# A change to a kernel

A Trainium2 kernel in raw Bass. Each change is traced through the code before it is run; then its result is given, and at the end why.

## The inputs

From the reference program:

~~~python
kernel_name = 'mk_decoder_preln_d1_seqx_r4_3c2e36'
~~~

The reference program's inputs, by name, type and shape:

~~~text
x: float32 [8, 256, 512]
ctx_2048: float32 [8, 256, 512]
mask_BxSx4224_bf0: bool [8, 256, 1056]
L0_attn_w_qkv: float32 [512, 1536]
L0_attn_w_out: float32 [512, 512]
L0_xattn_wq: float32 [512, 512]
L0_xattn_wk: float32 [512, 512]
L0_xattn_wv: float32 [512, 512]
L0_xattn_wo: float32 [512, 512]
L0_ffn_wg: float32 [512, 8]
L0_ffn_W: float32 [8, 512, 512]
L0_ffn_b: float32 [8, 512]
~~~

## The kernel

This version passes the check below. Parts that the changes do not touch are left out, as marked.

~~~python
from contextlib import ExitStack
import concourse.bass as bass
from concourse import mybir
F32 = mybir.dt.float32
F32R = mybir.dt.float32r
BF16 = mybir.dt.bfloat16
I32 = mybir.dt.int32
U32 = mybir.dt.uint32
ALU = mybir.AluOpType
ACT = mybir.ActivationFunctionType
AX = mybir.AxisListType
P = 128
B, S, D = 8, 256, 512
DC = D // P
TB = S // P
NT = B * TB
H, HD = 16, 32
HG = P // HD
G = H // HG
E = 8
STAGED = 3
# ... lines 22 to 24 left out
def free_ap(ap, offset, dims):
    return bass.AP(tensor=ap.tensor, offset=ap.offset + offset, ap=[list(ap.ap[0])] + dims)
# ... lines 27 to 32 left out
def three_pass(pe_matmul, out, lhs, rhs, first=True, last=True):
    (lh, ll), (rh, rl) = lhs, rhs
    steps = [(a, b) for a, b in zip(lh, rh)] + [(a, b) for a, b in zip(lh, rl)] + [(a, b) for a, b in zip(ll, rh)]
# ... lines 36 to 38 left out
def self_attention(nc, ident, x, w_qkv, w_out, x1, xin, xr, x1_out, x1_last_out, x1_first_in, stage, stage_in, next_weights):
    scale = float(HD) ** -0.5
    GH = G // 2
    HEAD_IN = 16 * 3
    NPROB, NPT = 4, 4
    STRIP = 352
    V_AT = {0: 0, 3: 128, 1: 192, 2: 288}
    with ExitStack() as cx:
        sb = lambda n, s, d=F32: cx.enter_context(nc.sbuf_tensor(n, s, d))
        ps = lambda n, s: cx.enter_context(nc.psum_tensor(n, s, F32))
        sem = lambda n: cx.enter_context(nc.semaphore(n))
# ... lines 50 to 74 left out
        consts, tick, tick_sp = sem("a_consts"), sem("a_tick"), sem("a_tick_sp")
        w_split_hi, w_split, wo_split = sem("w_split_hi"), sem("w_split"), sem("wo_split")
        ln_dve, ln_rstd, xn_ready = sem("a_ln_dve"), sem("a_ln_rstd"), sem("a_xn_ready")
        job_done, job_hi, job_ev = sem("a_job_done"), sem("a_job_hi"), sem("a_job_ev")
        stacked = [[sem(f"stacked_{half}_{j}") for j in range(HG)] for half in range(2)]
        s_done, mx_done, ex_done = sem("s_done"), sem("mx_done"), sem("ex_done")
# ... lines 81 to 84 left out
        SLOTS = {0: ["q3"], 2: ["k3"], 4: ["w0"], 5: ["w1", "X0"], 6: ["X1"], 7: ["y0"], 8: ["y1"], 9: ["q0"], 10: ["k0"],
                 11: ["q1", "k1"], 12: ["u0"], 13: ["u1"], 14: ["q2"], 15: ["k2"]}
        OWN, LATE = ("q3", "k3", "w0", "w1"), ("y0", "y1")
        ORDER = [j for s in sorted(SLOTS) for j in SLOTS[s]]
        PROLOGUE = ["X0", "X1", "q0", "k0", "q1", "k1", "q2", "k2", "u0", "u1"]
# ... lines 90 to 92 left out
        T_LAG, LO_LAG, RINV_LAG, AV_LAG, R_LAG, ON_LAG, OT_LAG = 2, 3, 3, 4, 5, 6, 7
        LO_JOB_LAG = 1
# ... lines 95 to 102 left out
        def number(j, n):
# ... lines 104 to 110 left out
        def hi_at(j, n):
            if isinstance(n, int) and n < 0:
                return PROLOGUE.index(j)
            order = [i for i in ORDER if has(i, n) and i not in LATE]
            return len(PROLOGUE) + n * HI_JOBS + order.index(j)
        def bank(j, n):
            return job_ps[(job_at(j, n) if isinstance(n, int) else len(PROLOGUE) - len(LATE) + number(j, n)) % 2]
# ... lines 118 to 152 left out
        def parts_of(j, n):
# ... lines 154 to 157 left out
            if j[0] in "uw":
                first = 0 if j[0] == "u" else GH * STRIP
# ... lines 160 to 166 left out
            at = lambda part: qk[:, i // GH, w + part, i % GH, :]
# ... lines 168 to 206 left out
        def _(pool):
# ... lines 208 to 211 left out
            nc.gpsimd.affine_select(out=ident[:], in_=ident[:], compare_op=ALU.not_equal, fill=1.0, base=0,
                                    pattern=[[-1, P]], channel_multiplier=1).then_inc(consts, 1)
            nc.gpsimd.affine_select(out=mask[:, P:], in_=mask[:, P:], compare_op=ALU.is_ge, fill=NEG, base=0,
                                    pattern=[[-1, P]], channel_multiplier=1).then_inc(consts, 1)
# ... lines 216 to 246 left out
        CONSTS = 9
        @block.scalar
        def _(act):
# ... lines 250 to 270 left out
            def slot(n, h):
                e = head_at(h, 0, n)
                if e is not None:
                    g, j = divmod(e, HG)
                    act.wait_ge(mx_done, n * H + h + 1)
                    for q, cols in ((0, slice(0, P)), (1, slice(P, 3 * P))):
                        a = nc.scalar.activation(prob[:, e % NPROB, cols], prob[:, e % NPROB, cols], ACT.Exp, scale=-1.0,
                                                 bias=nmax[:, e, q:q + 1], accum_out=rsum[:, g, q, j:j + 1])
# ... lines 279 to 307 left out
        def _(pe):
# ... lines 309 to 322 left out
            def slot(n, h):
# ... lines 324 to 343 left out
                if a is not None:
# ... lines 345 to 353 left out
                    at = g * STRIP + V_AT[j] - HD * j
# ... lines 355 to 379 left out
        def _(dve):
# ... lines 381 to 416 left out
            def slot(n, h):
                before = h - LO_JOB_LAG
# ... lines 419 to 450 left out
                if g is not None:
                    dve.wait_ge(ot_hi_done, groups_before(h, OT_LAG, n) + 1)
                    nc.vector.tensor_tensor(ot_lo[:, g, :], o_sb, ot_hi[:, g, :].bitcast(F32),
                                            ALU.subtract).then_inc(ot_done, 1)
                g = group_at(h, RINV_LAG, n)
                if g is not None:
                    before = groups_before(h, RINV_LAG, n)
                    dve.wait_ge(ex_done, before * HG + HG)
                    nc.vector.reciprocal(rinv8[:, g, :, :], rsum[:, g, :, :]).then_inc(rinv8_done, 1)
                    dve.wait_ge(rinv8_done, before + 1)
                    wait(dve, ot_done, before)
# ... lines 462 to 468 left out
            for h in range(H):
                slot(0, h)
            with dve.Fori(1, B - 1) as n:
                for h in range(H):
                    slot(n, h)
            for h in range(H):
# ... lines 475 to 481 stand in the diff
    KC = KEYS // P
    with ExitStack() as cx:
        sb = lambda n, s, d=F32: cx.enter_context(nc.sbuf_tensor("b_" + n, s, d))
        sem = lambda n: cx.enter_context(nc.semaphore("b_" + n))
        raw = stage + [sb("raw_o", [P, DC, D])]
        wt_hi = {n: sb(f"w{n}t_hi", [P, DC, D], F32R) for n in "qkvo"}
        wt_lo = {n: sb(f"w{n}t_lo", [P, DC, D], F32R) for n in "qkvo"}
        wg_sb = sb("wg", [P, DC, E])
# ... lines 490 to 492 left out
        xt_hi, xt_lo = sb("xt_hi", [P, DC, S], F32R), sb("xt_lo", [P, DC, S], F32R)
        qt_hi, qt_lo = sb("qt_hi", [P, DC, S], F32R), sb("qt_lo", [P, DC, S], F32R)
        kt_hi, kt_lo = sb("kt_hi", [P, DC, KEYS], F32R), sb("kt_lo", [P, DC, KEYS], F32R)
        v_hi, v_lo = sb("v_hi", [P, KC, D], F32R), sb("v_lo", [P, KC, D], F32R)
        smax, nmax, rsum, rinv = sb("smax", [P, TB]), sb("nmax", [P, TB]), sb("rsum", [P, TB]), sb("rinv", [P, TB])
        prob = sb("prob", [P, TB, KEYS])
# ... lines 499 to 509 stand in the diff
        c_hi, c_split = sem("c_hi"), sem("c_split")
        max_done, mx_done, ex_done, rinv_done = sem("max_done"), sem("mx_done"), sem("ex_done"), sem("rinv_done")
        ORDER = ("X0 X1 s0 s1 C0 C1 q0 q1 p0 p1 q2 q3 o0 o1 o2 o3 k0 y0 y1 k1 k2 k3 v0 Y0 Y1 v1 l0 l1").split()
        FRONT = "XCqkv"
        LAST = [j for j in ORDER if j[0] not in FRONT]
        PROLOGUE = ("wq0 wq1 wq2 wq3 wk0 wk1 X0 X1 wk2 wk3 q0 q1 C0 C1 q2 q3 wv0 wv1 k0 k1 wv2 wv3 k2 k3 wo0 v0 wo1 v1 "
# ... lines 516 to 518 left out
        def order(n):
            return ORDER if not isinstance(n, int) or n < B - 1 else LAST
        def count(j, n, kind):
            if isinstance(n, int) and n < 0:
                return kind(PROLOGUE).index(j)
            return len(kind(PROLOGUE)) + n * len(kind(ORDER)) + kind(order(n)).index(j)
# ... lines 525 to 530 stand in the diff
            return ring[(len(PROLOGUE) + order(n).index(j)) % RING]
        assert len(ORDER) % RING == 0
        def parts_of(j, n):
            b, i = bank(j, n), int(j[-1])
            toks = slice(i * P, (i + 1) * P)
            chunked = b[:, :].rearrange("p (c n) -> p c n", c=DC)
            return {"w": lambda: (wt_hi[j[1]][:, i, :], wt_lo[j[1]][:, i, :], b[:, :]),
# ... lines 538 to 540 left out
                    "k": lambda: (kt_hi[:, i, S:], kt_lo[:, i, S:], b[:, 0:S]),
                    "v": lambda: (v_hi[:, TB + i, :], v_lo[:, TB + i, :], b[:, :]),
                    "p": lambda: (pt_hi[:, 2 * i:2 * i + 2, :], pt_lo[:, 2 * i:2 * i + 2, :],
                                  b[:, :].rearrange("p (c n) -> p c n", c=2)),
                    "o": lambda: (ot_hi[:, i, :], ot_lo[:, i, :], b[:, 0:S])}[j[0]]()
        block = cx.enter_context(nc.Block())
        @block.sync
# ... lines 548 to 553 stand in the diff
            sp.wait_ge(x1_last_out, 16)
            sp.dma_start(xr[:], batch_rows(x1, 0)).then_inc(xr_in, 16)
            sp.dma_start(wg_sb[:], chunks(wg)).then_inc(wg_in, 16)
            sp.wait_ge(xn_ready, TB)
            sp.dma_start(xin[:], batch_rows(x1, 1)).then_inc(x_in, 16)
            sp.wait_ge(c_split, 1)
            sp.wait_ge(job_done, done_at("C1", -1))
            sp.dma_start(cin[:], batch_rows(ctx, 1)).then_inc(c_in, 16)
            for i, n in enumerate("qkv"):
                sp.wait_ge(job_done, done_at(f"w{n}3", -1))
                sp.dma_start(stage[i][:], w[i].rearrange("(c p) h -> p c h", p=P)).then_inc(expert_in[i], 16)
            def batch(n, more, load):
                if load:
                    sp.wait_ge(xn_ready, (n + 2) * TB)
                    sp.dma_start(xin[:], batch_rows(x1, n + 2)).then_inc(x_in, 16)
                    sp.wait_ge(c_split, n + 2)
                    sp.wait_ge(job_done, done_at("C1", n))
                    sp.dma_start(cin[:], batch_rows(ctx, n + 2)).then_inc(c_in, 16)
                sp.wait_ge(job_ev, ev_at("y1", n))
                sp.dma_start(batch_rows(x2n[:, 0:D], n), x2_sb[:]).then_inc(x2_out, 16)
                if more:
                    sp.dma_start(xr[:], batch_rows(x1, n + 1)).then_inc(xr_in, 16)
                sp.wait_ge(xn3_ready, (n + 1) * TB)
                sp.dma_start(batch_rows(x2n[:, D:], n), xn3_sb[:]).then_inc(xn3_out, 16)
# ... lines 578 to 583 left out
        def _(pool):
            nc.gpsimd.memset(expo[:], -0.5).then_inc(consts, 1)
            pool.wait_ge(consts, 1)
            def rstd_ln2(k):
                pool.wait_ge(ln_dve, k * 5 + 5)
                nc.gpsimd.tensor_tensor(rstd[:, 0, :], veps[:, 0, :], expo[:], ALU.pow).then_inc(ln_rstd, 1)
# ... lines 590 to 602 stand in the diff
                act.wait_ge(job_done, done_at(j, n))
                hi, _, src = parts_of(j, n)
                nc.scalar.copy(hi, src).then_inc(job_hi, 1)
# ... lines 606 to 612 left out
            def batch(n):
                for j in order(n):
                    if j[0] == "s":
                        q = int(j[1])
                        act.wait_ge(mx_done, n * TB + q + 1)
                        nc.scalar.activation(prob[:, q, :], bank(j, n)[:, :], ACT.Exp, scale=scale,
# ... lines 619 to 624 stand in the diff
            with act.Fori(1, B - 1) as n:
                batch(n)
            batch(B - 1)
        @block.tensor
        def _(pe):
            def wait_bank(j, n):
                if isinstance(n, int) and n < 0:
                    before, of = PROLOGUE.index(j) - RING, -1
# ... lines 633 to 635 left out
                else:
                    before = order(n).index(j) - RING
# ... lines 638 to 643 left out
                if last[0] == "s":
                    pe.wait_ge(ex_done, of * TB + int(last[1]) + 1)
                else:
                    pe.wait_ge(job_ev, ev_at(last, of))
            def job(j, n):
# ... lines 649 to 688 left out
                elif j[0] == "p":
                    pe.wait_ge(ex_done, (n + 1) * TB)
# ... lines 691 to 694 left out
                elif j[0] == "o":
                    if i == 0:
                        pe.wait_ge(job_ev, ev_at("p1", n))
# ... lines 698 to 702 left out
                elif j[0] == "y":
                    if i == 0:
                        pe.wait_ge(job_ev, ev_at("o3", n))
# ... lines 706 to 708 left out
                else:
                    if i == 0:
                        pe.wait_ge(job_ev, ev_at("Y1", n))
                    for c in chunks:
                        m = nc.tensor.matmul(b[:, 0:E], xt3[:, c, toks], wg_sb[:, c, :], start=c == 0, stop=c == DC - 1)
                m.then_inc(job_done, 1)
# ... lines 715 to 723 stand in the diff
            batch(B - 1)
        @block.vector
        def _(dve):
            def norm_stats(which, k, src, done):
                for t in range(TB):
                    nc.vector.bn_stats(stats[:, which, t, :], src[:, t, :]).then_inc(done, 1)
                for t in range(TB):
                    dve.wait_ge(done, k * 5 + 1 + t)
                    dve.sem_inc(tick, 1)
                    nc.vector.bn_aggr(mv[:, which, t, :], stats[:, which, t, :]).then_inc(done, 1)
                dve.wait_ge(done, k * 5 + 4)
                nc.vector.tensor_scalar(veps[:, which, :], mv[:, which, :, 1], EPS, None, ALU.add).then_inc(done, 1)
            def norm_apply(which, dst, src, ready):
                for t in range(TB):
                    nc.vector.tensor_scalar(dst[:, t, :], src[:, t, :], mv[:, which, t, 0:1], rstd[:, which, t:t + 1],
                                            ALU.subtract, ALU.mult).then_inc(ready, 1)
            def ln2_stats(k):
                if isinstance(k, int) and k == 0:
                    dve.wait_ge(x1_first_in, 16)
                else:
                    dve.wait_ge(x_in, k * 16)
                dve.sem_inc(tick, 1)
# ... lines 746 to 769 left out
            def batch(n):
                for j in order(n):
                    if j[0] == "s":
                        q = int(j[1])
                        dve.wait_ge(job_done, done_at(j, n))
                        dve.sem_inc(tick, 1)
                        nc.vector.tensor_reduce(smax[:, q:q + 1], bank(j, n)[:, :], AX.X, ALU.max).then_inc(max_done, 1)
# ... lines 777 to 779 left out
                    elif j[0] == "y":
# ... lines 781 to 786 left out
                        nc.vector.scalar_tensor_tensor(x2_sb[:, i, :], bank(j, n)[:, :], rinv[:, i:i + 1], xr[:, i, :],
                                                       ALU.mult, ALU.add).then_inc(job_ev, 1)
                    elif j[0] == "Y":
                        dve.wait_ge(job_done, done_at(j, n))
                        nc.vector.tensor_copy(xt3[:, :, int(j[1]) * P:(int(j[1]) + 1) * P],
# ... lines 792 to 801 stand in the diff
                        nc.vector.reciprocal(rinv[:], rsum[:]).then_inc(rinv_done, 1)
                    if j == "y1":
                        dve.wait_ge(job_ev, ev_at("y1", n))
                        dve.sem_inc(tick, 1)
                        norm_stats(1, n, x2_sb, ln3_dve)
                    if j == ("k1" if order(n) is ORDER else "y1"):
                        wait(dve, xn3_out, 16 * n)
                        dve.wait_ge(ln3_rstd, n + 1)
# ... lines 810 to 821 stand in the diff
    BEHIND = 5
    RX = 6
    FIRST = 5
    YB = 3
    RING = 7
# ... lines 827 to 833 stand in the diff
        wt_hi, wt_lo = sb("wt_hi", [P, DC, E * D], F32R), sb("wt_lo", [P, DC, E * D], F32R)
# ... lines 835 to 881 stand in the diff
        def turn(i, k):
            return i + k // RX
        def column(t, i, k, c):
            return t[:, k, c:c + 1] if isinstance(i, int) else t[:, bass.ds(i * RX + k, 1), c]
        @block.sync
        def _(sp):
            for e in range(E):
# ... lines 889 to 930 stand in the diff
            def gather(i, k):
                m = number_of(i, k)
                pool.wait_ge(gather_no_done, m + 1)
                pool.sem_inc(tick_pool, 1)
                pool.indirect_dma_start(rows(k, slice(0, 2 * D)), None, x2n,
                                        bass.IndirectOffsetOnAxis(ap=gather_no[:, k % RX, :], axis=0),
                                        bounds_check=N - 1, oob_is_err=False).then_inc(rows_in[k % RX], 16)
            def scatter(i, k):
# ... lines 939 to 941 left out
                pool.sem_inc(tick_pool, 1)
                pool.indirect_dma_start(out, bass.IndirectOffsetOnAxis(ap=scatter_no[:, k % RX, :], axis=0),
                                        y_sb[:, k % YB, :], None, bounds_check=N - 1, oob_is_err=False)\
                    .then_inc(out_done[k % RX], 16)
            def step(i, k):
# ... lines 947 to 949 left out
            blocks_loop(pool, step)
            for m in range(BLOCKS - BEHIND, BLOCKS):
                scatter(0, m)
            for k in range(BLOCKS - RX, BLOCKS):
# ... lines 954 to 974 stand in the diff
                m = number_of(i, k)
                act.wait_ge(t_done, m + 1)
                nc.scalar.copy(xt_hi[:, k % 2, :], t_ps[k % 2][:, :]).then_inc(xt_hi_done, 1)
                gather_numbers(i, k + AHEAD)
                if k >= 1:
                    scatter_numbers(i, k - 1)
            blocks_loop(act, step)
            scatter_numbers(0, BLOCKS - 1)
        @block.tensor
        def _(pe):
            def w_job(i):
# ... lines 986 to 990 left out
                for o in range(DC):
                    m = nc.tensor.transpose(ring[i % RING][:, o * P:(o + 1) * P],
                                            stage[e % STAGED][:, o, c * P:(c + 1) * P], ident[:])
# ... lines 994 to 1007 stand in the diff
            pe.wait_ge(w_split, W_JOBS)
            def transposes(i, k):
                m = number_of(i, k)
                pe.wait_ge(rows_in[k % RX], (turn(i, k) + 1) * 16)
# ... lines 1012 to 1017 left out
            def product(i, k):
                m = number_of(i, k)
                e = pe.value_load(owner_i[0:1, bass.ds(m, 1)] if not isinstance(m, int) else owner_i[0:1, m:m + 1],
                                  min_val=0, max_val=E - 1)
# ... lines 1022 to 1030 left out
            def step(i, k):
                transposes(i, k)
                if k >= 1:
                    product(i, k - 1)
            blocks_loop(pe, step)
# ... lines 1036 to 1077 stand in the diff
                e, c = divmod(i, DC)
                dve.wait_ge(w_hi_done, i + 1)
                nc.vector.tensor_tensor(wt_lo[:, c, e * D:(e + 1) * D], ring[i % RING][:, :],
                                        wt_hi[:, c, e * D:(e + 1) * D].bitcast(F32), ALU.subtract).then_inc(w_split, 1)
            dve.wait_ge(bias_in, 16)
            dve.wait_ge(owner_done, 1)
            def finish(i, k):
                m = number_of(i, k)
                e = dve.value_load(owner_i[0:1, bass.ds(m, 1)] if not isinstance(m, int) else owner_i[0:1, m:m + 1],
                                   min_val=0, max_val=E - 1)
                if k >= YB:
                    dve.wait_ge(out_done[(k - YB) % RX], (turn(i, k - YB) + 1) * 16)
# ... lines 1090 to 1094 left out
                nc.vector.scalar_tensor_tensor(y_sb[:, k % YB, :], y_sb[:, k % YB, :], gate, rows(k, slice(0, D)),
                                               ALU.mult, ALU.add).then_inc(fin_done, 1)
            def step(i, k):
                m = number_of(i, k)
                dve.wait_ge(xt_hi_done, m + 1)
                nc.vector.tensor_tensor(xt_lo[:, k % 2, :], t_ps[k % 2][:, :], xt_hi[:, k % 2, :].bitcast(F32),
                                        ALU.subtract).then_inc(xt_done, 1)
                if k >= 1:
                    finish(i, k - 1)
            blocks_loop(dve, step)
            finish(0, BLOCKS - 1)
# ... lines 1106 to 1115 stand in the diff
        x1_out, x1_last_out, x2n_out = sem("x1_out"), sem("x1_last_out"), (sem("x2_out"), sem("xn3_out"))
        rows_tensor = lambda n: cx.enter_context(nc.sbuf_tensor(n, [P, TB, D], F32))
        xin, xr = rows_tensor("xin"), rows_tensor("xr")
        x1_first_in = sem("x1_first_in")
        stage_in = [cx.enter_context(nc.semaphore(f"stage_in{i}")) for i in range(STAGED)]
        expert_in = [cx.enter_context(nc.semaphore(f"expert_in{i}")) for i in range(STAGED)]
# ... lines 1122 to 1131 stand in the diff
    import numpy as np
    from concourse.bass_utils import run_bass_kernel_spmd
    rows = lambda t: np.ascontiguousarray(np.asarray(t).reshape(B * S, D))
    arrays = {"x": rows(x), "ctx": rows(ctx_2048), "w_qkv": L0_attn_w_qkv, "w_out": L0_attn_w_out, "wq": L0_xattn_wq,
              "wk": L0_xattn_wk, "wv": L0_xattn_wv, "wo": L0_xattn_wo, "wg": L0_ffn_wg, "w": L0_ffn_W,
              "bias": L0_ffn_b}
# ... lines 1138 to 1145 left out
~~~

## The check

Each version is built for the chip and then run in the instruction-level simulator with its race detector on. The run must end, and the outputs must be finite and agree with the reference within bounds. A version can fail by a data race, a semaphore race, a deadlock, NaN or inf, wrong values, a read of memory that it has not written, or a refusal by the build. The simulator fills memory that was never written with NaN and refuses most reads of bytes that still belong to an earlier tile.

## Change 1, to the kernel above

~~~diff
--- before.py
+++ after.py
@@ -475,7 +475,102 @@
                 slot(B - 1, h)
             for h in range(EPILOGUE_SLOTS):
                 slot(B, h)
-def cross_attention(nc, ident, logits, x1, x1_out, x1_last_out, x1_first_in, ctx, wv, wo, wg, x2n, x2n_out, xin, xr, x2_sb, xn3_sb, stage, stage_in, w, expert_in):
+class Routing:
+    SLOTS_OF = B * S
+    ROWS = E * SLOTS_OF + (E + 3) * P
+    STEPS = 9
+    def __init__(self, nc, cx):
+        sb = lambda n, s, d=F32: cx.enter_context(nc.sbuf_tensor("r_" + n, s, d))
+        sem = lambda n: cx.enter_context(nc.semaphore("r_" + n))
+        self.table = nc.dram_tensor("slots", [self.ROWS, 2], I32).ap()
+        self.logits = sb("logits", [P, TB, E])
+        self.lmax, self.diff, self.eq = sb("lmax", [P, TB]), sb("diff", [P, TB, E]), sb("eq", [P, TB, E])
+        self.ex, self.gsum = sb("ex", [P, TB, E]), sb("gsum", [P, TB])
+        self.rank_i, self.rank = sb("rank_i", [P, E], I32), sb("rank", [P, E])
+        self.best, self.onehot = sb("best", [P, TB]), sb("onehot", [P, TB, E], BF16)
+        self.before, self.ones = sb("before", [P, P], BF16), sb("ones", [P, P], BF16)
+        self.next_i, self.next = sb("next_i", [P, E], I32), sb("next", [P, E])
+        self.place, self.slot, self.slot_i = sb("place", [P, TB, E]), sb("slot", [P, TB]), sb("slot_i", [P, TB], U32)
+        self.entry = sb("entry", [P, TB, 2], I32)
+        self.token = sb("token", [P, TB])
+        self.ranks_ps = cx.enter_context(nc.psum_tensor("r_ranks", [P, TB + 1, E], F32))
+        self.consts, self.token_done, self.entries_in = sem("consts"), sem("token_done"), sem("entries_in")
+        self.step, self.diff_done, self.ex_done = sem("step"), sem("diff_done"), sem("ex_done")
+        self.onehot_done, self.gate_done = sem("onehot_done"), sem("gate_done")
+        self.ranks_done, self.slot_done = sem("ranks_done"), sem("slot_done")
+    CONSTS = 8
+    def constants(self, nc, pool):
+        nc.gpsimd.memset(self.before[:], 1.0).then_inc(self.consts, 1)
+        nc.gpsimd.memset(self.ones[:], 1.0).then_inc(self.consts, 1)
+        nc.gpsimd.iota(self.rank_i[:], pattern=[[-1, E]], base=E, channel_multiplier=0).then_inc(self.consts, 1)
+        nc.gpsimd.iota(self.next_i[:], pattern=[[self.SLOTS_OF, E]], base=0, channel_multiplier=0).then_inc(self.consts, 1)
+        nc.gpsimd.iota(self.entry[:, :, 0], pattern=[[P, TB]], base=0, channel_multiplier=1).then_inc(self.token_done, 1)
+        pool.wait_ge(self.consts, 4)
+        pool.wait_ge(self.token_done, 1)
+        nc.gpsimd.tensor_copy(self.rank[:], self.rank_i[:]).then_inc(self.consts, 1)
+        nc.gpsimd.tensor_copy(self.next[:], self.next_i[:]).then_inc(self.consts, 1)
+        nc.gpsimd.tensor_copy(self.token[:], self.entry[:, :, 0]).then_inc(self.consts, 1)
+        nc.gpsimd.affine_select(out=self.before[:], in_=self.before[:], compare_op=ALU.is_gt, fill=0.0, base=0,
+                                pattern=[[1, P]], channel_multiplier=-1).then_inc(self.consts, 1)
+    def choose(self, nc, dve, n):
+        done = n * self.STEPS
+        over_e = lambda t: free_ap(t, 0, [[1, TB], [0, E]])
+        nc.vector.tensor_reduce(self.lmax[:], self.logits[:], AX.X, ALU.max).then_inc(self.step, 1)
+        dve.wait_ge(self.step, done + 1)
+        nc.vector.tensor_tensor(self.diff[:], self.logits[:], over_e(self.lmax[:]), ALU.subtract).then_inc(self.diff_done, 1)
+        nc.vector.tensor_tensor(self.eq[:], self.logits[:], over_e(self.lmax[:]), ALU.is_equal).then_inc(self.step, 1)
+        dve.wait_ge(self.step, done + 2)
+        nc.vector.tensor_tensor(self.eq[:], self.eq[:], free_ap(self.rank[:], 0, [[0, TB], [1, E]]), ALU.mult)\
+            .then_inc(self.step, 1)
+        dve.wait_ge(self.step, done + 3)
+        nc.vector.tensor_reduce(self.best[:], self.eq[:], AX.X, ALU.max).then_inc(self.step, 1)
+        dve.wait_ge(self.step, done + 4)
+        nc.vector.tensor_tensor(self.onehot[:], self.eq[:], over_e(self.best[:]), ALU.is_equal).then_inc(self.onehot_done, 1)
+        dve.wait_ge(self.ex_done, n + 1)
+        nc.vector.tensor_reduce(self.gsum[:], self.ex[:], AX.X, ALU.add).then_inc(self.step, 1)
+        dve.wait_ge(self.step, done + 5)
+        dve.wait_ge(self.token_done, n + 1)
+        nc.vector.reciprocal(self.entry[:, :, 1].bitcast(F32), self.gsum[:]).then_inc(self.gate_done, 1)
+    def exponentials(self, nc, act, n):
+        act.wait_ge(self.diff_done, n + 1)
+        nc.scalar.activation(self.ex[:], self.diff[:], ACT.Exp).then_inc(self.ex_done, 1)
+    def count(self, nc, pe, n):
+        pe.wait_ge(self.onehot_done, n + 1)
+        out, oh = self.ranks_ps, self.onehot
+        nc.tensor.matmul(out[:, 0, :], self.before[:], oh[:, 0, :], start=True, stop=True)
+        for t in range(TB):
+            nc.tensor.matmul(out[:, t + 1, :], self.ones[:], oh[:, 0, :], start=True, stop=False)
+            m = nc.tensor.matmul(out[:, t + 1, :], (self.before if t + 1 < TB else self.ones)[:], oh[:, 1, :],
+                                 start=False, stop=True)
+        m.then_inc(self.ranks_done, 1)
+    assert TB == 2
+    def place_tokens(self, nc, dve, n):
+        done = n * self.STEPS
+        dve.wait_ge(self.ranks_done, n + 1)
+        nc.vector.tensor_tensor(self.place[:], self.ranks_ps[:, 0:TB, :], free_ap(self.next[:], 0, [[0, TB], [1, E]]),
+                                ALU.add).then_inc(self.step, 1)
+        dve.wait_ge(self.step, done + 6)
+        nc.vector.tensor_tensor(self.place[:], self.place[:], self.onehot[:], ALU.mult).then_inc(self.step, 1)
+        nc.vector.tensor_tensor(self.next[:], self.next[:], self.ranks_ps[:, TB, :], ALU.add).then_inc(self.step, 1)
+        dve.wait_ge(self.step, done + 8)
+        nc.vector.tensor_reduce(self.slot[:], self.place[:], AX.X, ALU.add).then_inc(self.step, 1)
+        dve.wait_ge(self.step, done + 9)
+        nc.vector.tensor_copy(self.slot_i[:], self.slot[:]).then_inc(self.slot_done, 1)
+    def store_entries(self, nc, pool, tick, n, more):
+        pool.wait_ge(self.gate_done, n + 1)
+        pool.wait_ge(self.slot_done, n + 1)
+        pool.sem_inc(tick, 1)
+        for t in range(TB):
+            pool.indirect_dma_start(self.table, bass.IndirectOffsetOnAxis(ap=self.slot_i[:, t:t + 1], axis=0),
+                                    self.entry[:, t, :], None).then_inc(self.entries_in, 16)
+        if more:
+            pool.wait_ge(self.entries_in, (n + 1) * 16 * TB)
+            pool.sem_inc(tick, 1)
+            nc.gpsimd.tensor_scalar(self.token[:], self.token[:], float(S), None, ALU.add).then_inc(self.consts, 1)
+            pool.wait_ge(self.consts, n + self.CONSTS + 1)
+            pool.sem_inc(tick, 1)
+            nc.gpsimd.tensor_copy(self.entry[:, :, 0], self.token[:]).then_inc(self.token_done, 1)
+def cross_attention(nc, ident, routing, x1, x1_out, x1_last_out, x1_first_in, ctx, wv, wo, wg, x2n, x2n_out, xin, xr, x2_sb, xn3_sb, stage, stage_in, w, expert_in):
     scale = float(D) ** -0.5
     RING = 7
     KEYS = 2 * S
@@ -499,11 +594,14 @@
         pt_hi, pt_lo = sb("pt_hi", [P, KC, S], F32R), sb("pt_lo", [P, KC, S], F32R)
         ot_hi, ot_lo = sb("ot_hi", [P, DC, S], F32R), sb("ot_lo", [P, DC, S], F32R)
         xt3 = sb("xt3", [P, DC, S])
+        unused = sb("unused", [P, Routing.ROWS // P, 2], I32)
+        assert Routing.ROWS % P == 0
         ring = [cx.enter_context(nc.psum_tensor(f"b_bank{i}", [P, D], F32)) for i in range(RING)]
         w_in = stage_in + [sem("wo_in")]
         wg_in, x_in, xr_in, c_in = (sem(n) for n in ("wg_in", "x_in", "xr_in", "c_in"))
         x2_out, xn3_out = x2n_out
-        consts, tick = sem("consts"), sem("tick")
+        consts, unused_done, init_in = sem("consts"), sem("unused_done"), sem("init_in")
+        tick, tick_pool = sem("tick"), sem("tick_pool")
         ln_dve, ln_rstd, xn_ready = sem("ln_dve"), sem("ln_rstd"), sem("xn_ready")
         ln3_dve, ln3_rstd, xn3_ready = sem("ln3_dve"), sem("ln3_rstd"), sem("xn3_ready")
         job_done, job_hi, job_ev = sem("job_done"), sem("job_hi"), sem("job_ev")
@@ -525,6 +623,10 @@
         done_at = lambda j, n: count(j, n, list) + 1
         ev_at = lambda j, n: count(j, n, ev_jobs) + 1
         hi_at = lambda j, n: count(j, n, hi_jobs) + 1
+        def has_routing(n):
+            return not isinstance(n, int) or n > 0
+        def route_after(n):
+            return "C1" if order(n) is ORDER else "s1"
         def bank(j, n):
             if isinstance(n, int) and n < 0:
                 return ring[PROLOGUE.index(j) % RING]
@@ -548,6 +650,8 @@
         def _(sp):
             chunks = lambda t: t.rearrange("(c p) n -> p c n", p=P)
             sp.dma_start(cin[:], batch_rows(ctx, 0)).then_inc(c_in, 16)
+            sp.wait_ge(unused_done, 2)
+            sp.dma_start(routing.table.rearrange("(p k) c -> p k c", p=P), unused[:]).then_inc(init_in, 16)
             sp.dma_start(raw[2][:], chunks(wv)).then_inc(w_in[2], 16)
             sp.dma_start(raw[3][:], chunks(wo)).then_inc(w_in[3], 16)
             sp.wait_ge(x1_out, 16 * (B - 1))
@@ -590,13 +694,23 @@
             def rstd_ln3(k):
                 pool.wait_ge(ln3_dve, k * 5 + 5)
                 nc.gpsimd.tensor_tensor(rstd[:, 1, :], veps[:, 1, :], expo[:], ALU.pow).then_inc(ln3_rstd, 1)
+            nc.gpsimd.memset(unused[:], 0).then_inc(unused_done, 1)
+            pool.wait_ge(unused_done, 1)
+            nc.gpsimd.iota(unused[:, :, 0], pattern=[[1, Routing.ROWS // P]], base=B * S, channel_multiplier=Routing.ROWS // P)\
+                .then_inc(unused_done, 1)
             rstd_ln2(0)
+            routing.constants(nc, pool)
             rstd_ln2(1)
-            with pool.Fori(0, B - 2) as n:
+            rstd_ln3(0)
+            rstd_ln2(2)
+            pool.wait_ge(init_in, 16)
+            with pool.Fori(1, B - 2) as n:
+                routing.store_entries(nc, pool, tick_pool, n - 1, True)
                 rstd_ln3(n)
                 rstd_ln2(n + 2)
-            rstd_ln3(B - 2)
-            rstd_ln3(B - 1)
+            for n in (B - 2, B - 1):
+                routing.store_entries(nc, pool, tick_pool, n - 1, True)
+                rstd_ln3(n)
         @block.scalar
         def _(act):
             def hi_part(j, n):
@@ -619,6 +733,8 @@
                                              bias=nmax[:, q:q + 1], accum_out=rsum[:, q:q + 1]).then_inc(ex_done, 1)
                     if j in hi_jobs(order(n)):
                         hi_part(j, n)
+                    if j == route_after(n) and has_routing(n):
+                        routing.exponentials(nc, act, n - 1)
                     if j == "o3" and order(n) is ORDER:
                         ctx_hi(n + 1)
             batch(0)
@@ -715,9 +831,12 @@
             for j in PROLOGUE:
                 job(j, -1)
             pe.wait_ge(wg_in, 16)
+            pe.wait_ge(routing.consts, Routing.CONSTS)
             def batch(n):
                 for j in order(n):
                     job(j, n)
+                    if j == "p1" and has_routing(n):
+                        routing.count(nc, pe, n - 1)
             batch(0)
             with pe.Fori(1, B - 1) as n:
                 batch(n)
@@ -792,10 +911,15 @@
                                               bank(j, n)[:, :].rearrange("p (c n) -> p c n", c=DC)).then_inc(job_ev, 1)
                     elif j[0] == "l":
                         dve.wait_ge(job_done, done_at(j, n))
-                        nc.vector.tensor_copy(logits[:, bass.ds(n * TB + int(j[1]), 1), :],
-                                              bank(j, n)[:, 0:E].unsqueeze(1)).then_inc(job_ev, 1)
+                        nc.vector.tensor_copy(routing.logits[:, int(j[1]), :], bank(j, n)[:, 0:E]).then_inc(job_ev, 1)
                     else:
                         lo_part(j, n)
+                    if j == route_after(n) and has_routing(n):
+                        dve.wait_ge(job_ev, ev_at("l1", n - 1))
+                        dve.sem_inc(tick, 1)
+                        routing.choose(nc, dve, n - 1)
+                    if j == "o0" and has_routing(n):
+                        routing.place_tokens(nc, dve, n - 1)
                     if j == "o3" and order(n) is ORDER:
                         ctx_lo(n + 1)
                     if j == "p1":
@@ -810,12 +934,13 @@
                         norm_apply(1, xn3_sb, x2_sb, xn3_ready)
                     if j in ("k3", "v1") and (not isinstance(n, int) or n < B - 2):
                         (ln2_stats if j == "k3" else ln2_apply)(n + 2)
+            dve.wait_ge(routing.consts, Routing.CONSTS)
             batch(0)
             with dve.Fori(1, B - 2) as n:
                 batch(n)
             batch(B - 2)
             batch(B - 1)
-def mixture_of_experts(nc, ident, logits, x2n, x2n_out, w, bias, table, out, stage, expert_in):
+def mixture_of_experts(nc, ident, routing, x2n, x2n_out, w, bias, out, stage, expert_in):
     N = B * S
     BLOCKS = NT + E - 1
     AHEAD = 4
@@ -827,7 +952,7 @@
     W_JOBS = E * DC
     assert (BLOCKS - FIRST) % RX == 0 and RX % YB == 0 and FIRST > YB and RX > BEHIND
     assert STAGED * DC * D == RX * 2 * D and RX % STAGED == 0
-    TABLE_PARTS = [(0, 4), (4, 12), (12, BLOCKS)]
+    assert E * Routing.SLOTS_OF + (BLOCKS + AHEAD - N // P) * P <= Routing.ROWS
     with ExitStack() as cx:
         sb = lambda n, s, d=F32: cx.enter_context(nc.sbuf_tensor("c_" + n, s, d))
         sem = lambda n: cx.enter_context(nc.semaphore("c_" + n))
@@ -835,47 +960,40 @@
         bias_sb = sb("bias", [P, E * D])
         xt_hi, xt_lo = sb("xt_hi", [P, 2, D], F32R), sb("xt_lo", [P, 2, D], F32R)
         y_sb = sb("y_sb", [P, YB, D])
-        lmax, diff, eq = sb("lmax", [P, NT]), sb("diff", [P, NT, E]), sb("eq", [P, NT, E])
-        ex, gsum = sb("ex", [P, NT, E]), sb("gsum", [P, NT])
-        rank_i, rank = sb("rank_i", [P, E], I32), sb("rank", [P, E])
-        best, onehot = sb("best", [P, NT]), sb("onehot", [P, NT, E], BF16)
-        before, ones = sb("before", [P, P], BF16), sb("ones", [P, P], BF16)
+        upto = sb("upto", [P, E, E])
         full_i, full = sb("full_i", [P, NT], I32), sb("full", [P, NT])
-        upto = sb("upto", [P, E, E])
-        block_i, block_no = sb("block_i", [P, BLOCKS], I32), sb("block_no", [P, BLOCKS])
+        block_i, block_no = sb("block_i", [P, BLOCKS + AHEAD], I32), sb("block_no", [P, BLOCKS + AHEAD])
+        first_i, first = sb("first_i", [P, E], I32), sb("first", [P, E])
         number = sb("number", [P, E])
         over, blocks = sb("over", [P, E, NT]), sb("blocks", [P, E])
-        cum, end, start = sb("cum", [P, E, E]), sb("end", [P, E]), sb("start", [P, E])
-        past, owner, owner_i = sb("past", [P, BLOCKS, E]), sb("owner", [P, BLOCKS]), sb("owner_i", [P, BLOCKS], I32)
-        place, slot, slot_i = sb("place", [P, NT, E]), sb("slot", [P, NT]), sb("slot_i", [P, NT], U32)
-        entry = sb("entry", [P, NT, 2], I32)
-        unused = sb("unused", [P, BLOCKS, 2], I32)
+        cum, end, skip = sb("cum", [P, E, E]), sb("end", [P, E]), sb("skip", [P, E])
+        past, owner = sb("past", [P, BLOCKS + AHEAD, E]), sb("owner", [P, BLOCKS + AHEAD])
+        owner_i = sb("owner_i", [P, BLOCKS + AHEAD], I32)
+        at, at_sum, at_i = sb("at", [P, BLOCKS + AHEAD, E]), sb("at_sum", [P, BLOCKS + AHEAD]), sb("at_i", [P, BLOCKS + AHEAD], I32)
         tab = sb("tab", [P, BLOCKS + AHEAD, 2], I32)
         gather_no, scatter_no = sb("gather_no", [P, RX, 1], U32), sb("scatter_no", [P, RX, 1], U32)
-        route_ps = cx.enter_context(nc.psum_tensor("c_route", [P, 2, NT * E], F32))
         ring = [cx.enter_context(nc.psum_tensor(f"c_bank{i}", [P, D], F32)) for i in range(RING)]
         t_ps, y_ps = ring[0:2], ring[2:4]
-        bias_in, init_in, entries_in = sem("bias_in"), sem("init_in"), sem("entries_in")
+        bias_in = sem("bias_in")
         w_in = expert_in
         rows_in, out_done = [sem(f"rows_in{i}") for i in range(RX)], [sem(f"out_done{i}") for i in range(RX)]
-        tab_in = [sem(f"tab_in{i}") for i in range(len(TABLE_PARTS))]
-        consts, route, diff_done, ex_done = sem("consts"), sem("route"), sem("diff_done"), sem("ex_done")
-        onehot_done, ranks_done, entry_done, slot_done = sem("onehot_done"), sem("ranks_done"), sem("entry_done"), sem("slot_done")
-        owner_done, tick_pool = sem("owner_done"), sem("tick_pool")
+        tab_in = [sem(f"tab_in{i}") for i in range(RX)]
+        consts, route, at_done = sem("consts"), sem("route"), sem("at_done")
+        owner_done, tick_pool, tick_act = sem("owner_done"), sem("tick_pool"), sem("tick_act")
         w_done, w_hi_done, w_split = sem("w_done"), sem("w_hi_done"), sem("w_split")
         gather_no_done, scatter_no_done = sem("gather_no_done"), sem("scatter_no_done")
         t_done, xt_hi_done, xt_done = sem("t_done"), sem("xt_hi_done"), sem("xt_done")
         y_done, bias_done, fin_done = sem("y_done"), sem("bias_done"), sem("fin_done")
         block = cx.enter_context(nc.Block())
-        CONSTS_INIT, CONSTS = 8, 13
+        CONSTS = 9
         def rows(k, columns):
             place, part = divmod(k % RX, RX // STAGED)
             return stage[place][:].rearrange("p c n -> p (c n)")[:, part * 2 * D + columns.start:part * 2 * D + columns.stop]
-        def blocks_loop(engine, step):
-            for k in range(FIRST):
+        def blocks_loop(engine, step, first=FIRST, blocks=BLOCKS):
+            for k in range(first):
                 step(0, k)
-            with engine.Fori(0, (BLOCKS - FIRST) // RX) as i:
-                for k in range(FIRST, FIRST + RX):
+            with engine.Fori(0, (blocks - first) // RX) as i:
+                for k in range(first, first + RX):
                     step(i, k)
         def number_of(i, k):
             return i * RX + k
@@ -889,42 +1007,34 @@
                 if e >= STAGED:
                     sp.wait_ge(w_done, (e - STAGED + 1) * DC)
                     sp.dma_start(stage[e % STAGED][:], w[e].rearrange("(c p) h -> p c h", p=P)).then_inc(w_in[e % STAGED], 16)
-                if e == 0:
-                    sp.wait_ge(consts, CONSTS_INIT)
-                    sp.dma_start(table.rearrange("(j p) c -> p j c", p=P), unused[:]).then_inc(init_in, 16)
-                if e == 1:
-                    sp.dma_start(bias_sb[:], bass.AP(tensor=bias.tensor, offset=bias.offset, ap=[[0, P], [1, E * D]]))\
-                        .then_inc(bias_in, 16)
-            sp.wait_ge(entries_in, 16 * NT)
-            rows_of = table.rearrange("(j p) c -> p j c", p=P)
-            for (a, b), s in zip(TABLE_PARTS, tab_in):
-                sp.dma_start(tab[:, a:b, :], rows_of[:, a:b, :]).then_inc(s, 16)
+            sp.wait_ge(routing.entries_in, 16 * NT)
+            sp.wait_ge(at_done, 1)
+            def entries(i, k):
+                m = number_of(i, k)
+                if k >= RX:
+                    sp.wait_ge(tab_in[k % RX], 16 * turn(i, k))
+                row = sp.value_load(at_i[0:1, m:m + 1] if isinstance(m, int) else at_i[0:1, bass.ds(m, 1)],
+                                    min_val=0, max_val=Routing.ROWS - P)
+                place = tab[:, m, :] if isinstance(m, int) else tab[:, bass.ds(m, 1), :].rearrange("p o c -> p (o c)")
+                sp.dma_start(place, routing.table[bass.ds(row, P), :]).then_inc(tab_in[k % RX], 16)
+            alone = RX + (BLOCKS + AHEAD) % RX
+            blocks_loop(sp, entries, alone, BLOCKS + AHEAD)
+            sp.dma_start(bias_sb[:], bass.AP(tensor=bias.tensor, offset=bias.offset, ap=[[0, P], [1, E * D]]))\
+                .then_inc(bias_in, 16)
         @block.gpsimd
         def _(pool):
-            nc.gpsimd.memset(unused[:], 0).then_inc(consts, 1)
-            pool.wait_ge(consts, 1)
-            nc.gpsimd.iota(unused[:, :, 0], pattern=[[P, BLOCKS]], base=N, channel_multiplier=1).then_inc(consts, 1)
-            nc.gpsimd.iota(rank_i[:], pattern=[[-1, E]], base=E, channel_multiplier=0).then_inc(consts, 1)
-            nc.gpsimd.memset(before[:], 1.0).then_inc(consts, 1)
-            nc.gpsimd.memset(ones[:], 1.0).then_inc(consts, 1)
             nc.gpsimd.memset(upto[:], 1.0).then_inc(consts, 1)
-            nc.gpsimd.memset(tab[:, BLOCKS:, :], 0).then_inc(consts, 1)
-            pool.wait_ge(consts, 7)
-            nc.gpsimd.tensor_copy(rank[:], rank_i[:]).then_inc(consts, 1)
-            nc.gpsimd.affine_select(out=before[:], in_=before[:], compare_op=ALU.is_gt, fill=0.0, base=0,
-                                    pattern=[[1, P]], channel_multiplier=-1).then_inc(consts, 1)
+            nc.gpsimd.iota(full_i[:], pattern=[[P, NT]], base=0, channel_multiplier=0).then_inc(consts, 1)
+            nc.gpsimd.iota(block_i[:], pattern=[[1, BLOCKS + AHEAD]], base=0, channel_multiplier=0).then_inc(consts, 1)
+            nc.gpsimd.iota(first_i[:], pattern=[[Routing.SLOTS_OF, E]], base=0, channel_multiplier=0).then_inc(consts, 1)
+            pool.wait_ge(consts, 4)
             nc.gpsimd.affine_select(out=upto[:], in_=upto[:], compare_op=ALU.is_ge, fill=0.0, base=0,
                                     pattern=[[1, E], [-1, E]], channel_multiplier=0).then_inc(consts, 1)
-            nc.gpsimd.iota(full_i[:], pattern=[[P, NT]], base=0, channel_multiplier=0).then_inc(consts, 1)
-            nc.gpsimd.iota(block_i[:], pattern=[[1, BLOCKS]], base=0, channel_multiplier=0).then_inc(consts, 1)
-            nc.gpsimd.iota(entry[:, :, 0], pattern=[[P, NT]], base=0, channel_multiplier=1).then_inc(consts, 1)
-            pool.wait_ge(entry_done, 1)
-            pool.wait_ge(consts, CONSTS)
-            pool.wait_ge(slot_done, 1)
-            pool.wait_ge(init_in, 16)
-            for t in range(NT):
-                pool.indirect_dma_start(table, bass.IndirectOffsetOnAxis(ap=slot_i[:, t:t + 1], axis=0),
-                                        entry[:, t, :], None).then_inc(entries_in, 16)
+            nc.gpsimd.tensor_copy(full[:], full_i[:]).then_inc(consts, 1)
+            nc.gpsimd.tensor_copy(block_no[:], block_i[:]).then_inc(consts, 1)
+            nc.gpsimd.tensor_copy(first[:], first_i[:]).then_inc(consts, 1)
+            nc.gpsimd.memset(at[:], 0.0).then_inc(consts, 1)
+            routing.store_entries(nc, pool, tick_pool, B - 1, False)
             for s in x2n_out:
                 pool.wait_ge(s, 16 * B)
             pool.wait_ge(w_done, W_JOBS)
@@ -954,21 +1064,18 @@
                 pool.wait_ge(out_done[k % RX], 16 * (turn(0, k) + 1))
         @block.scalar
         def _(act):
-            act.wait_ge(diff_done, 1)
-            nc.scalar.activation(ex[:], diff[:], ACT.Exp).then_inc(ex_done, 1)
+            routing.exponentials(nc, act, B - 1)
             for e in range(E):
                 for c in range(DC):
                     i = e * DC + c
                     act.wait_ge(w_done, i + 1)
                     nc.scalar.copy(wt_hi[:, c, e * D:(e + 1) * D], ring[i % RING][:, :]).then_inc(w_hi_done, 1)
             def gather_numbers(i, k):
-                m = number_of(i, k)
+                act.wait_ge(tab_in[k % RX], (turn(i, k) + 1) * 16)
+                act.sem_inc(tick_act, 1)
                 nc.scalar.copy(gather_no[:, k % RX, :], column(tab, i, k, 0)).then_inc(gather_no_done, 1)
             def scatter_numbers(i, k):
                 nc.scalar.copy(scatter_no[:, k % RX, :], column(tab, i, k, 0)).then_inc(scatter_no_done, 1)
-            for s in tab_in:
-                act.wait_ge(s, 16)
-            act.wait_ge(consts, CONSTS)
             for m in range(AHEAD):
                 gather_numbers(0, m)
             def step(i, k):
@@ -994,14 +1101,7 @@
                 m.then_inc(w_done, 1)
             for i in range(DC):
                 w_job(i)
-            pe.wait_ge(consts, CONSTS)
-            pe.wait_ge(onehot_done, 1)
-            flat = onehot[:].rearrange("p t e -> p (t e)")
-            nc.tensor.matmul(route_ps[:, 0, :], before[:], flat, start=True, stop=False)
-            for t in range(NT - 1):
-                nc.tensor.matmul(route_ps[:, 0, (t + 1) * E:], ones[:],
-                                 free_ap(onehot[:], t * E, [[0, NT - 1 - t], [1, E]]), start=False, stop=t == NT - 2)
-            nc.tensor.matmul(route_ps[:, 1, :], ones[:], flat, start=True, stop=True).then_inc(ranks_done, 1)
+            routing.count(nc, pe, B - 1)
             for i in range(DC, W_JOBS):
                 w_job(i)
             pe.wait_ge(owner_done, 1)
@@ -1036,42 +1136,29 @@
             product(0, BLOCKS - 1)
         @block.vector
         def _(dve):
-            over_e = lambda t: free_ap(t, 0, [[1, NT], [0, E]])
-            over_t = lambda t: free_ap(t, 0, [[0, NT], [1, E]])
             steps = [0]
             def then(instruction):
                 steps[0] += 1
                 instruction.then_inc(route, 1)
                 dve.wait_ge(route, steps[0])
-            then(nc.vector.tensor_reduce(lmax[:], logits[:], AX.X, ALU.max))
-            nc.vector.tensor_tensor(diff[:], logits[:], over_e(lmax[:]), ALU.subtract).then_inc(diff_done, 1)
-            then(nc.vector.tensor_tensor(eq[:], logits[:], over_e(lmax[:]), ALU.is_equal))
+            routing.choose(nc, dve, B - 1)
+            routing.place_tokens(nc, dve, B - 1)
             dve.wait_ge(consts, CONSTS)
-            then(nc.vector.tensor_tensor(eq[:], eq[:], over_t(rank[:]), ALU.mult))
-            then(nc.vector.tensor_reduce(best[:], eq[:], AX.X, ALU.max))
-            nc.vector.tensor_tensor(onehot[:], eq[:], over_e(best[:]), ALU.is_equal).then_inc(onehot_done, 1)
-            dve.wait_ge(ex_done, 1)
-            then(nc.vector.tensor_reduce(gsum[:], ex[:], AX.X, ALU.add))
-            nc.vector.reciprocal(entry[:, :, 1].bitcast(F32), gsum[:]).then_inc(entry_done, 1)
-            nc.vector.tensor_copy(full[:], full_i[:]).then_inc(route, 1)
-            then(nc.vector.tensor_copy(block_no[:], block_i[:]))
-            steps[0] += 1
-            dve.wait_ge(ranks_done, 1)
-            then(nc.vector.tensor_reduce(number[:], free_ap(route_ps[:, 1, :], 0, [[1, E], [E, NT]]), AX.X, ALU.add))
+            then(nc.vector.tensor_tensor(number[:], routing.next[:], first[:], ALU.subtract))
             then(nc.vector.tensor_tensor(over[:], free_ap(number[:], 0, [[1, E], [0, NT]]),
                                          free_ap(full[:], 0, [[0, E], [1, NT]]), ALU.is_gt))
             then(nc.vector.tensor_reduce(blocks[:], over[:], AX.X, ALU.add))
+            nc.vector.tensor_scalar(skip[:], blocks[:], -float(P), float(Routing.SLOTS_OF), ALU.mult, ALU.add)\
+                .then_inc(route, 1)
+            steps[0] += 1
             then(nc.vector.tensor_tensor(cum[:], upto[:], free_ap(blocks[:], 0, [[0, E], [1, E]]), ALU.mult))
             then(nc.vector.tensor_reduce(end[:], cum[:], AX.X, ALU.add))
-            then(nc.vector.tensor_tensor(start[:], end[:], blocks[:], ALU.subtract))
-            then(nc.vector.tensor_scalar(start[:], start[:], float(P), None, ALU.mult))
-            then(nc.vector.tensor_tensor(place[:], route_ps[:, 0, :].rearrange("p (t e) -> p t e", e=E),
-                                         over_t(start[:]), ALU.add))
-            then(nc.vector.tensor_tensor(place[:], place[:], onehot[:], ALU.mult))
-            then(nc.vector.tensor_reduce(slot[:], place[:], AX.X, ALU.add))
-            nc.vector.tensor_copy(slot_i[:], slot[:]).then_inc(slot_done, 1)
-            then(nc.vector.tensor_tensor(past[:], free_ap(end[:], 0, [[0, BLOCKS], [1, E]]),
-                                         free_ap(block_no[:], 0, [[1, BLOCKS], [0, E]]), ALU.is_le))
+            then(nc.vector.tensor_tensor(past[:], free_ap(end[:], 0, [[0, BLOCKS + AHEAD], [1, E]]),
+                                         free_ap(block_no[:], 0, [[1, BLOCKS + AHEAD], [0, E]]), ALU.is_le))
+            then(nc.vector.tensor_tensor(at[:, :, 0:E - 1], past[:, :, 0:E - 1],
+                                         free_ap(skip[:], 0, [[0, BLOCKS + AHEAD], [1, E - 1]]), ALU.mult))
+            then(nc.vector.tensor_reduce(at_sum[:], at[:], AX.X, ALU.add))
+            nc.vector.scalar_tensor_tensor(at_i[:], block_no[:], float(P), at_sum[:], ALU.mult, ALU.add).then_inc(at_done, 1)
             then(nc.vector.tensor_reduce(owner[:], past[:], AX.X, ALU.add))
             nc.vector.tensor_scalar(owner_i[:], owner[:], float(E - 1), None, ALU.min).then_inc(owner_done, 1)
             for i in range(W_JOBS):
@@ -1106,10 +1193,8 @@
 def program(nc, x, ctx, w_qkv, w_out, wq, wk, wv, wo, wg, w, bias, out):
     with ExitStack() as cx:
         ident = cx.enter_context(nc.sbuf_tensor("ident", [P, P], F32))
-        logits = cx.enter_context(nc.sbuf_tensor("logits", [P, NT, E], F32))
         x1 = nc.dram_tensor("x1", [B * S, D], F32).ap()
         x2n = nc.dram_tensor("x2n", [B * S, 2 * D], F32).ap()
-        table = nc.dram_tensor("slots", [P * (NT + E - 1), 2], I32).ap()
         stage_tensor = lambda i: cx.enter_context(nc.sbuf_tensor(f"stage{i}", [P, DC, D], F32))
         stage = [stage_tensor(0), stage_tensor(1)]
         sem = lambda n: cx.enter_context(nc.semaphore(n))
@@ -1122,10 +1207,11 @@
         self_attention(nc, ident, x, w_qkv, w_out, x1, xin, xr, x1_out, x1_last_out, x1_first_in,
                        stage, stage_in, (wq, wk))
         stage += [stage_tensor(2)]
+        routing = Routing(nc, cx)
         x2_sb, xn3_sb = rows_tensor("x2_sb"), rows_tensor("xn3_sb")
-        cross_attention(nc, ident, logits, x1, x1_out, x1_last_out, x1_first_in, ctx, wv, wo, wg, x2n, x2n_out, xin, xr, x2_sb,
+        cross_attention(nc, ident, routing, x1, x1_out, x1_last_out, x1_first_in, ctx, wv, wo, wg, x2n, x2n_out, xin, xr, x2_sb,
                         xn3_sb, stage, stage_in, w, expert_in)
-        mixture_of_experts(nc, ident, logits, x2n, x2n_out, w, bias, table, out, stage, expert_in)
+        mixture_of_experts(nc, ident, routing, x2n, x2n_out, w, bias, out, stage, expert_in)
 def kernel(x, ctx_2048, mask_BxSx4224_bf0, L0_attn_w_qkv, L0_attn_w_out, L0_xattn_wq, L0_xattn_wk, L0_xattn_wv,
            L0_xattn_wo, L0_ffn_wg, L0_ffn_W, L0_ffn_b):
     import concourse.bacc as bacc
~~~

### Trace

1. The diff, in order.
 - New `Routing`: DRAM `slots` [17792, 2]; SBUF tensors for one batch; PSUM `r_ranks` [P, 3, 8]; semaphores `step`, `diff_done`, `ex_done`, `onehot_done`, `gate_done`, `ranks_done`, `slot_done`, `token_done`, `entries_in`, `consts`.
 - Cross attention: adds `unused`, `unused_done`, `init_in`, `tick_pool`; SP initialises the table; Pool, ACT, PE and DVE get routing calls; `l` jobs write `routing.logits`.
 - MoE: old routing, `route_ps`, `TABLE_PARTS` and `init_in` removed; `at`, `at_sum`, `at_i`, `skip` and `first` added; `tab_in` becomes six semaphores; SP loads `tab` per block through `value_load`; `blocks_loop` gains arguments; bias load moves last.
 - `program`: `logits` and `table` removed, `routing` created.

2. Count of `routing.consts`. Two memsets and two iotas give 4, matching `pool.wait_ge(self.consts, 4)`. Three copies and the `affine_select` give 8 = `CONSTS`. Each `store_entries(n)` with `more` adds one, and waits `n + 9`: n=0 waits 9, n=6 waits 15. The ninth increment follows `gate_done`, which follows the DVE wait for 8. Exact.

3. Count of `step`, 9 per batch. `choose`: lmax 1, eq 2, product 3, best 4, gsum 5. `place_tokens`: place 6, product 7, next 8, slot 9. The waits are 1 to 5, then 6, 8, 9. Batch 3 starts at 27 and ends at 36, equal to `done` of batch 4. `next` is read before it is updated, with the wait for 6 between, and the wait for 8 covers the update before the following batch.

4. Reuse of single-batch buffers. Can DVE overwrite `diff` while ACT reads it? The previous `choose` waited `ex_done`. `ex` is rewritten only after the next `diff_done`, issued after gsum was waited at `done + 5`. `onehot` is rewritten after `place_tokens` waited `ranks_done`. `logits` is rewritten by `l0` after `choose` on the same DVE, whose reads are covered by the `step` waits and by `ex_done`. Each closes.

5. Can DVE overwrite `entry[:, :, 1]` or `slot_i` while the indirect DMAs read them? `choose(n)` waits `token_done >= n + 1`. That comes from `store_entries(n - 1)`, after `pool.wait_ge(self.entries_in, (n + 1) * 16 * TB)`: 32 after batch 0, both DMAs complete. Two DMAs share the semaphore, but only the full total is awaited. The `slot_i` write follows in program order. For n=0 the iota gives `token_done` 1. For n=7, `store_entries(6, True)` gives 8. Closed.

6. Pool `token`: `tensor_scalar` in place, then a copy into `entry[:, :, 0]`. The Trainium skill says consecutive Pool instructions are not a barrier between cores, so waits matter; `pool.wait_ge(self.consts, n + self.CONSTS + 1)` stands between. The next in-place update follows `gate_done`, where DVE has waited `token_done`. Values: p + 128t + 256n, the right token number.

7. Deadlock in the first and middle trips. Pool: ln2(0), constants, ln2(1), ln3(0), ln2(2), `init_in`, then for n=1..5 store(n-1), ln3(n), ln2(n+2), then store(5), ln3(6), store(6), ln3(7). All of ln2 0..7 and ln3 0..7 appear. In batch 1: DVE at C1 does `choose(0)`, whose `ex_done` comes from ACT at its own C1; ACT waits only for `diff_done`, issued after DVE finishes `lo_part` C1, whose hi half ACT has already made. PE `count` after p1 waits `onehot_done`, produced before DVE reaches q0. DVE places at o0, after PE's count. Pool's store(0) needs `slot_done`, before y1 and its ln3 statistics. No cycle.

8. Last trip, n=7: `LAST` begins s0, s1, p0, p1, o0. `route_after` gives s1. ACT at s1 exponentiates `prob`, then waits `diff_done`; DVE publishes the maximum in its s branch (part of it is left out) and then chooses. `ev_at("l1", 6)` uses `ORDER`, which contains l1. `count` after p1 and placement after o0 keep the order. Closed.

9. Ranks in PSUM. `out[:, 0]` = before·oh0, `out[:, 1]` = ones·oh0 + before·oh1, `out[:, 2]` = ones·oh0 + ones·oh1. The skill page "PSUM — Partial Sum Buffer" says that `start` clears the written bits of the whole bank in the quadrants. Does that destroy a group? Groups run one after another, each closed before the next start, and finished data stays. Correct. PE writes and DVE reads of this bank are ordered by `ranks_done` and the next `onehot_done`. Each DVE instruction takes one PSUM input.

10. PSUM space: 7 ring banks plus one for `r_ranks` is 8 in both phases. The old MoE also placed a part-bank tensor (1024 bytes) before its 7-bank ring, so the smaller size raises no new straddle.

11. SBUF. `unused` is 139·2·4 = 1112 bytes and routing about 1.1 KB, while `logits` of 512 goes. The cross-attention total cannot be formed, since lines are left out; the printed tensors come to about 189 KB of 208 KiB. MoE: large tensors 203264, routing about 1060, small ones about 4000, near 208300 of about 212,800. The removed small ones exceed the added ones, so MoE shrinks.

12. Table initialisation. Row p·139+k gets 2048+p·139+k and gate 0: memset, a wait, iota, then SP waits `unused_done` 2. Pool waits `init_in` before the first store. Every padding index is at least N, so the bounds check skips it.

13. Row addresses. `at_i[m]` = 128m + sum of past·(2048 − 128·blocks) over seven experts. For owner e this is 2048e + 128(m − start_e). Column 7 of `at` stays zero from the memset, counted in `CONSTS` = 9 (4 + 1 + 3 + 1). Extreme: all tokens at expert 7, m=26: 14336 + 3328 = 17664 = `ROWS - P`. In bounds exactly. Padding blocks past the end read initialised rows. `number` = `next - first`, exact in fp32.

14. `tab` loop. BLOCKS + AHEAD = 27, `alone` = 6 + 3 = 9, 18/6 = 3 trips, m = 9..26. At m=9 SP waits `tab_in[3] >= 16` (m=3 done). k=12, i=0: waits 32 on `tab_in[0]`, after m=0 and 6. i=2, k=14: m=26, waits 16·4 on `tab_in[2]` after m=2, 8, 14, 20. ACT waits `(turn + 1) * 16`: m=9 gives 32, m=26 gives 80. Since SP issues the next DMA of a semaphore only after the earlier total, no increment is mixed.

15. Is `value_load` on SP ordered with its data? `sp.wait_ge(at_done, 1)` precedes it, and `at_done` rides on the write of `at_i`. The dynamic view `tab[:, bass.ds(m, 1), :]` has unit middle extent and reshapes to [P, 2]. `table[bass.ds(row, P), :]` matches. `entries_in` 256 = 16·NT covers all 16 stores.

16. MoE order. Pool stores before waiting `w_done`; SP's weight loads wait only `w_done`; PE counts after four jobs, needing only DVE's first work. DVE waits `bias_in` after all weight jobs, and SP's bias load waits on nothing later. `scatter_numbers` reads a column already awaited by `gather_numbers`. The removed `consts` wait on ACT guarded the zeroed tail of `tab`, now loaded by DMA.

17. Weighing. No count, lifetime or address fails. The riskiest new access is the DVE write of `entry` and `slot_i` beside the indirect DMAs, closed by `dve.wait_ge(self.token_done, n + 1)`. Residual risk lies in the builder's acceptance of SP register loads and in left-out lines. The forecast is a pass.

Verdict before the run: it passes the check (chance of passing: 80 in 100).

### Result

The version passed the check.

## Why change 1 passed

A near version failed with a semaphore race:

~~~text
SemaphoreRace: Activation (I-5640) waits for semaphore $200 c_tab_in0 >= 16, which can be met by SP (I-5194) (incremented it to 16) and also by SP (I-5333) (incremented it to 32): on hardware the wait may pass after either.
~~~

From that version to this one:

~~~diff
--- before.py
+++ after.py
@@ -1012,10 +1012,12 @@
             def entries(i, k):
                 m = number_of(i, k)
+                if k >= RX:
+                    sp.wait_ge(tab_in[k % RX], 16 * turn(i, k))
                 row = sp.value_load(at_i[0:1, m:m + 1] if isinstance(m, int) else at_i[0:1, bass.ds(m, 1)],
                                     min_val=0, max_val=Routing.ROWS - P)
                 place = tab[:, m, :] if isinstance(m, int) else tab[:, bass.ds(m, 1), :].rearrange("p o c -> p (o c)")
                 sp.dma_start(place, routing.table[bass.ds(row, P), :]).then_inc(tab_in[k % RX], 16)
-            assert (BLOCKS + AHEAD - 3) % RX == 0
-            blocks_loop(sp, entries, 3, BLOCKS + AHEAD)
+            alone = RX + (BLOCKS + AHEAD) % RX
+            blocks_loop(sp, entries, alone, BLOCKS + AHEAD)
             sp.dma_start(bias_sb[:], bass.AP(tensor=bias.tensor, offset=bias.offset, ap=[[0, P], [1, E * D]]))\
                 .then_inc(bias_in, 16)
~~~

The near version broke at the `tab` load in the mixture of experts. Six semaphores serve BLOCKS + AHEAD = 27 DMAs, so blocks 0, 6, 12, 18 and 24 share `tab_in[0]`. The near version had no wait on SP before a reuse. The message names the result: Activation's wait for `c_tab_in0 >= 16` could be met by the SP increment to 16 and by the one to 32, which fit blocks 0 and 6.

The passing version adds `sp.wait_ge(tab_in[k % RX], 16 * turn(i, k))`. Block 6 is issued only after the count is 16, block 12 only after 32.

The guard `if k >= RX` is a Python test on the position, not on the block. With `first` = 3 the loop covers positions 3 to 8, and 3 to 5 would skip the wait on later trips, when they are blocks 9 to 11 and beyond. `alone` = 6 + 3 = 9 makes the positions 9 to 14, all guarded.

The rule comes from the message. The DMA skill page gives the chip's reason: increments arrive one engine at a time, so two DMAs in flight on one semaphore can reach 16 before the first has landed, and ACT could copy a stale entry (not run).

The trace in hindsight. The forecast was right. Step 14 decided it: it ran 9 + 3·6 = 27 blocks and got the waits 16, 32 and 64 on SP, 32 and 80 on ACT, all of which recount, and saw why increments cannot mix. Step 17 ranks `entry` and `slot_i` as riskiest; the near run puts the failure at `tab_in`.

Step 11 is false in "about 189 KB": the printed cross-attention tensors sum to 191,256 bytes, `cin` not included. Its mixture-of-experts total, 208,304 bytes, recounts.

Step 10 rests on a guess about PSUM placement, and steps 7 and 8 partly on left-out lines. The pass settles for the checker the fit in both memories, the SP register loads and the absence of a deadlock.

To carry over. When a DMA stream moves to a rotating set of semaphores, check that the issuing engine waits for each semaphore's previous total before reusing it, or that the reuse is otherwise ordered after that total or after every wait for it. Where a Python test guards that wait inside a hardware loop, check that every position in the loop body satisfies it.
